# A change to a kernel

A Trainium2 kernel in Tile for eight cores. Each change is traced through the code before it is run; then its result is given, and at the end why.

## The reference

~~~python
import numpy as np
import jax
import jax.numpy as jnp
def _softmax(x, axis=-1):
    return jax.nn.softmax(x, axis=axis)
def _gelu(x):
    return jax.nn.gelu(x, approximate=True)
def _silu(x):
    return jax.nn.silu(x)
def _sigmoid(x):
    return jax.nn.sigmoid(x)
def _layernorm(x, axis=-1, eps=1e-05):
    m = jnp.mean(x, axis=axis, keepdims=True)
    v = jnp.var(x, axis=axis, keepdims=True)
    return (x - m) / jnp.sqrt(v + eps)
def _scatter_add(tgt, idx, src, axis=0):
    return tgt.at[idx].add(src)
def _segment_sum(src, seg, n):
    return jax.ops.segment_sum(src, seg, n)
kernel_name = 'mk_decoder_preln_d1_seqx_r8_1ecade'
def setup_float32(seed: int=0):
    np.random.seed(seed)
    _w = jnp.asarray
    def _rec_inputs():
        import jax
        import jax.numpy as jnp
        _rk = jax.random.key(0)
        x = -0.000125 + 0.9999 * jax.random.normal(jax.random.fold_in(_rk, 1), (2, 256, 128), jnp.float32)
        _lenS = 256 - jax.random.randint(jax.random.fold_in(_rk, 7), (2,), 0, max(1, 256 // 4) + 1, jnp.int32)
        _lenS2 = 512 - jax.random.randint(jax.random.fold_in(_rk, 8), (2,), 0, max(1, 512 // 4) + 1, jnp.int32)
        _ctx_1024P = jax.random.normal(jax.random.fold_in(_rk, 11), (2, 16, 128), jnp.float32)
        _ctx_1024c = jax.random.dirichlet(jax.random.fold_in(_rk, 511), 0.3 * jnp.ones((16,), jnp.float32), (2, 512))
        _ctx_1024t = jnp.einsum('bsk,bkd->bsd', _ctx_1024c, _ctx_1024P)
        _ctx_1024t = _ctx_1024t * jax.lax.rsqrt(jnp.mean(jnp.square(_ctx_1024t)) + 1e-12) * 0.953939
        ctx_1024 = 0.00222621 + 0.99962 * (_ctx_1024t + 0.3 * jax.random.normal(jax.random.fold_in(_rk, 611), (2, 512, 128), jnp.float32))
        return (x, ctx_1024)
    x, ctx_1024 = _rec_inputs()
    def _L0_attn_setup():
        import jax, jax.numpy as jnp
        import numpy as np
        B, P, D = (8, 128, 128)
        H, N = (16, 64)
        key = jax.random.key(0)
        k1, k2, k3 = jax.random.split(key, 3)
        inputs = jax.random.normal(k1, (B, P, D), dtype=jnp.float32)
        w_qkv = jax.random.normal(k2, (H, 3, D, N), dtype=jnp.float32) * 0.05
        w_o = jax.random.normal(k3, (N * H, D), dtype=jnp.float32) * 0.05
        return {'inputs': inputs, 'w_qkv': w_qkv, 'w_o': w_o}
    _L0_attn_all = _L0_attn_setup()
    _L0_attn_in = {k: v for k, v in _L0_attn_all.items() if k in ('w_qkv', 'w_o')}
    del _L0_attn_all
    def _L0_xattn_setup():
        import jax, jax.numpy as jnp
        import numpy as np
        key = jax.random.key(0)
        k1, k2 = jax.random.split(key)
        B, T, K, D = (8, 512, 64, 128)
        X = jax.random.normal(k1, (B, T, D), dtype=jnp.float32)
        C = jax.random.normal(k2, (B, K, D), dtype=jnp.float32)
        sim_alpha = jnp.ones((1,), dtype=jnp.float32)
        sim_beta = jnp.zeros((1,), dtype=jnp.float32)
        return {'X': X, 'C': C, 'sim_alpha': sim_alpha, 'sim_beta': sim_beta}
    _L0_xattn_all = _L0_xattn_setup()
    _L0_xattn_in = {k: v for k, v in _L0_xattn_all.items() if k in ('sim_alpha', 'sim_beta')}
    del _L0_xattn_all
    def _L0_ffn_setup():
        import jax, jax.numpy as jnp
        import numpy as np
        from jax import lax
        D = 128
        H = 512
        E = 8
        TOPK = 2
        key = jax.random.key(0)
        ks = jax.random.split(key, 7)
        s = 0.02
        return {'x': jax.random.normal(ks[0], (2, 256, D), dtype=jnp.float32), 'W1': jax.random.normal(ks[1], (E, D, H), dtype=jnp.float32) * s, 'b1': jnp.zeros((E, H), dtype=jnp.float32), 'W2': jax.random.normal(ks[2], (E, H, D), dtype=jnp.float32) * s, 'b2': jnp.zeros((E, D), dtype=jnp.float32), 'Wr': jax.random.normal(ks[3], (D, E), dtype=jnp.float32) * s, 'br': jnp.zeros((E,), dtype=jnp.float32)}
    _L0_ffn_all = _L0_ffn_setup()
    _L0_ffn_in = {k: v for k, v in _L0_ffn_all.items() if k in ('W1', 'b1', 'W2', 'b2', 'Wr', 'br')}
    del _L0_ffn_all
    return {'x': x, 'ctx_1024': ctx_1024, 'L0_attn_w_qkv': _L0_attn_in['w_qkv'], 'L0_attn_w_o': _L0_attn_in['w_o'], 'L0_xattn_sim_alpha': _L0_xattn_in['sim_alpha'], 'L0_xattn_sim_beta': _L0_xattn_in['sim_beta'], 'L0_ffn_W1': _L0_ffn_in['W1'], 'L0_ffn_b1': _L0_ffn_in['b1'], 'L0_ffn_W2': _L0_ffn_in['W2'], 'L0_ffn_b2': _L0_ffn_in['b2'], 'L0_ffn_Wr': _L0_ffn_in['Wr'], 'L0_ffn_br': _L0_ffn_in['br']}
def reference_float32(x, ctx_1024, L0_attn_w_qkv, L0_attn_w_o, L0_xattn_sim_alpha, L0_xattn_sim_beta, L0_ffn_W1, L0_ffn_b1, L0_ffn_W2, L0_ffn_b2, L0_ffn_Wr, L0_ffn_br):
    import jax
    import jax.numpy as jnp
    def _L0_attn_ref(inputs, w_qkv, w_o):
        import jax, jax.numpy as jnp
        import numpy as np
        B, P, D = (8, 128, 128)
        H, N = (16, 64)
        proj = jnp.einsum('bpv,havn->bhapn', inputs, w_qkv)
        q = proj[:, :, 0]
        k = proj[:, :, 1]
        v = proj[:, :, 2]
        head_dim = q.shape[-1]
        scale = 1.0 / jnp.sqrt(jnp.asarray(head_dim, dtype=jnp.float32))
        scores = jnp.einsum('bhqn,bhkn->bhqk', q, k) * scale
        attn = jax.nn.softmax(scores, axis=-1)
        out = jnp.einsum('bhqk,bhkn->bhqn', attn, v)
        b, h, p, n = out.shape
        concat = out.transpose(0, 2, 1, 3).reshape(b, p, h * n)
        return jnp.einsum('bpi,ij->bpj', concat, w_o)
    def _L0_xattn_ref(X, C, sim_alpha, sim_beta):
        import jax, jax.numpy as jnp
        import numpy as np
        K = C.shape[1]
        sim = jax.nn.sigmoid(sim_beta + sim_alpha * jnp.einsum('bkd,btd->bkt', C, X))
        max_idx = jnp.argmax(sim, axis=1)
        mask = jax.nn.one_hot(max_idx, K, axis=1, dtype=sim.dtype)
        sim_out = sim * mask
        agg = jnp.einsum('bkt,btd->bkd', sim_out, X) + C
        denom = jnp.sum(mask, axis=-1, keepdims=True) + 1.0
        out_k = agg / denom
        out = jnp.einsum('bkt,bkd->btd', sim, out_k)
        return X + out
    def _L0_ffn_ref(x, W1, b1, W2, b2, Wr, br):
        import jax, jax.numpy as jnp
        import numpy as np
        from jax import lax
        D = 128
        H = 512
        E = 8
        TOPK = 2
        B, S, _ = x.shape
        xf = x.reshape(-1, D)
        logits = xf @ Wr + br
        topv, _ = lax.top_k(logits, TOPK)
        thresh = topv[:, TOPK - 1:TOPK]
        masked = jnp.where(logits >= thresh, logits, -jnp.inf)
        weights = jax.nn.softmax(masked, axis=-1)
        h = jax.nn.gelu(jnp.einsum('td,edh->eth', xf, W1) + b1[:, None, :], approximate=False)
        expert_out = jnp.einsum('eth,ehd->etd', h, W2) + b2[:, None, :]
        out = jnp.einsum('etd,te->td', expert_out, weights)
        return out.reshape(B, S, D)
    x = x + _L0_attn_ref(_layernorm(x, axis=-1), L0_attn_w_qkv, L0_attn_w_o)
    x = x + _L0_xattn_ref(_layernorm(x, axis=-1), ctx_1024, L0_xattn_sim_alpha, L0_xattn_sim_beta)
    x = x + _L0_ffn_ref(_layernorm(x, axis=-1), L0_ffn_W1, L0_ffn_b1, L0_ffn_W2, L0_ffn_b2, L0_ffn_Wr, L0_ffn_br)
    return x
_drawn_inputs = setup_float32
def setup_float32(seed=0):
    import zlib
    import numpy as np
    out = dict(_drawn_inputs(seed))
    spreads = {'L0_ffn_b1': (0.0, 2.0), 'L0_ffn_b2': (0.0, 2.0), 'L0_ffn_br': (0.0, 2.0)}
    factors = {'L0_ffn_W1': 8.0, 'L0_ffn_W2': 8.0, 'L0_ffn_Wr': 8.0}
    for name, (base, spread) in spreads.items():
        noise = np.random.default_rng([zlib.crc32(name.encode()), seed]).standard_normal(out[name].shape)
        drawn = base * np.exp(spread * noise) if base else spread * noise
        out[name] = jnp.asarray(drawn.astype(out[name].dtype))
    for name, factor in factors.items():
        out[name] = (out[name] * factor).astype(out[name].dtype)
    return out
def setup_inputs():
    return {k: jnp.asarray(v).astype(jnp.bfloat16) for k, v in setup_float32(0).items()}
def reference(**inputs):
    out = reference_float32(**{k: v.astype(jnp.float32) for k, v in inputs.items()})
    return jax.tree.map(lambda v: v.astype(jnp.bfloat16), out)
~~~

## The kernel

This version passes the check below. Lines that stand in the diff are not repeated here, as marked.

~~~python
import concourse.bass as bass
from concourse import mybir
from concourse.masks import make_identity
AF = mybir.ActivationFunctionType
# ... lines 5 to 12 stand in the diff
    return {
        "ctx_1024": ("core_a", None, None),
        "L0_attn_w_qkv": (("core_a", "core_b", "hbm"), None, None, None),
# ... lines 16 to 268 stand in the diff
~~~

## The check

Each version is built for the chip and then run in the instruction-level simulator with its race detector on. The run must end, and the outputs must be finite and agree with the reference within bounds. A version can fail by a data race, a semaphore race, a deadlock, NaN or inf, wrong values, a read of memory that it has not written, or a refusal by the build. The simulator fills memory that was never written with NaN and refuses most reads of bytes that still belong to an earlier tile. Tile gives a tile its slot at its first write; tiles of one tag take their slots in the order in which the code first writes them, while other ready work may be reordered; a deadlock over slots is found when the kernel is built.

## Change 1, to the kernel above

~~~diff
--- before.py
+++ after.py
@@ -5,8 +5,10 @@
 ALU = mybir.AluOpType
 AX = mybir.AxisListType
 BF = mybir.dt.bfloat16
+F16 = mybir.dt.float16
 F32 = mybir.dt.float32
 U16 = mybir.dt.uint16
+ET = mybir.EngineType
 GROUPS = [list(range(8))]
 GW = 144
 def input_shard_spec():
@@ -16,253 +18,381 @@
     }
 def kernel(tc, ins, outs):
     nc = tc.nc
-    out = outs[0]
+    with tc.sbuf_pool(name="sb", bufs=1) as sb, tc.psum_pool(name="ps", bufs=1) as ps:
+        with tc.manual_schedule(engines={ET.PE, ET.DVE, ET.Activation, ET.SP}):
+            body(tc, nc, sb, ps, ins, outs[0])
+def body(tc, nc, sb, ps, ins, out):
+    mm, act, vec = nc.tensor.matmul, nc.scalar.activation, nc.vector
     x, ctx = ins["x"], ins["ctx_1024"]
-    pid = nc.partition_id()
-    with tc.sbuf_pool(name="sb", bufs=1) as sb, tc.psum_pool(name="ps", bufs=1) as ps:
-        def psum(tag, shape, dtype, bufs):
-            return ps.tile(shape, dtype, tag=tag, bufs=bufs, name=tag)
-        xall = sb.tile([128, 4, 128], BF, name="xall")
-        nc.sync.dma_start(out=xall[:], in_=x[:, :, :].flatten().rearrange("(i p d) -> p i d", p=128, d=128))
-        wqkv = sb.tile([128, 3, 2, 64], BF, name="wqkv")
-        for h in range(2):
-            nc.scalar.dma_start(out=wqkv[:, :, h, :], in_=ins["L0_attn_w_qkv"][h, :, :, :].rearrange("a d n -> d a n"))
-        cr = sb.tile([128, 4, 129], BF, name="cr")
-        nc.sync.dma_start(out=cr[:, :, 0:128], in_=ctx[0, :, :].rearrange("(j p) d -> p j d", p=128))
-        ab = sb.tile([128, 2], BF, name="ab")
-        nc.scalar.dma_start(out=ab[:, 0:1], in_=ins["L0_xattn_sim_alpha"][:].unsqueeze(0).to_broadcast([128, 1]))
-        nc.scalar.dma_start(out=ab[:, 1:2], in_=ins["L0_xattn_sim_beta"][:].unsqueeze(0).to_broadcast([128, 1]))
-        wo = sb.tile([128, 8, 128], BF, name="wo")
-        nc.sync.dma_start(out=wo[:], in_=ins["L0_attn_w_o"][:, :].rearrange("(r p) d -> p r d", p=128))
-        xown = sb.tile([64, 128], BF, name="xown")
-        nc.sync.dma_start(out=xown[:], in_=x[:, :, :].rearrange("b t d -> (b t) d")[bass.ds(pid * 64, 64), :])
-        w1 = sb.tile([128, 8, 512], BF, name="w1")
-        nc.sync.dma_start(out=w1[:], in_=ins["L0_ffn_W1"][:, :, :].rearrange("e d h -> d e h"))
-        w2 = sb.tile([128, 8, 4, 128], BF, name="w2")
-        nc.sync.dma_start(out=w2[:], in_=ins["L0_ffn_W2"][:, :, :].rearrange("e (c p) d -> p e c d", p=128))
-        b1 = sb.tile([8, 4, 128], BF, name="b1")
-        for j in range(4):
-            nc.sync.dma_start(out=b1[:, j, :], in_=ins["L0_ffn_b1"][2 * j:2 * j + 2, :].rearrange("e (c h) -> (e c) h", c=4))
-        b2 = sb.tile([1, 1024], BF, name="b2")
-        nc.sync.dma_start(out=b2[:], in_=ins["L0_ffn_b2"][:, :].flatten().unsqueeze(0))
-        wr = sb.tile([128, 8], BF, name="wr")
-        nc.sync.dma_start(out=wr[:], in_=ins["L0_ffn_Wr"][:, :])
-        br = sb.tile([1, 8], BF, name="br")
-        nc.sync.dma_start(out=br[:], in_=ins["L0_ffn_br"][:].unsqueeze(0))
-        ident = sb.tile([128, 128], BF, name="ident")
-        make_identity(nc, ident[:])
-        ones = sb.tile([128, 64], BF, name="ones")
-        nc.gpsimd.memset(ones[:], 1.0)
-        nc.gpsimd.memset(cr[:, :, 128:129], 1.0)
-        npow = sb.tile([128, 4], F32, name="npow")
-        nc.gpsimd.memset(npow[:], -0.5)
-        ebase = sb.tile([64, 8], F32, name="ebase")
-        nc.gpsimd.memset(ebase[:], 2.718281828459045)
-        iot = sb.tile([64, 512], U16, name="iot")
-        nc.gpsimd.iota(iot[:], pattern=[[1, 512]], base=0, channel_multiplier=0)
-        ind = sb.tile([8, 8, 64], BF, name="ind")
-        nc.gpsimd.memset(ind[:], 0.0)
-        nc.gpsimd.affine_select(out=ind[:], in_=ind[:], compare_op=ALU.not_equal, fill=1.0, base=0,
-                                pattern=[[-1, 8], [0, 64]], channel_multiplier=1)
-        abf = sb.tile([128, 2], F32, name="abf")
-        nc.gpsimd.tensor_copy(out=abf[:], in_=ab[:])
-        def layernorm_stats(src, n, p, nm):
-            st = sb.tile([p, n, 6], F32, name=nm + "_st")
-            mv = sb.tile([p, n, 2], F32, name=nm + "_mv")
-            rs = sb.tile([p, n], F32, name=nm + "_rs")
-            for i in range(n):
-                nc.vector.bn_stats(out=st[:, i, :], in_=src[:, i, :])
-                nc.vector.bn_aggr(out=mv[:, i, :], in_=st[:, i, :])
-            ve = sb.tile([p, n], F32, name=nm + "_ve")
-            nc.vector.tensor_scalar(out=ve[:], in0=mv[:, :, 1], scalar1=1e-5, scalar2=None, op0=ALU.add)
-            nc.gpsimd.tensor_tensor(out=rs[:], in0=ve[:], in1=npow[0:p, 0:n], op=ALU.pow)
-            return mv, rs
-        mv, rs = layernorm_stats(xall, 4, 128, "ln1")
-        xn = sb.tile([128, 4, 128], BF, name="xn")
-        xnT = sb.tile([128, 512], BF, name="xnT")
-        tp = psum("g", [128, 512], BF, 2)
+    def bank(shape, dtype=F32):
+        return ps.tile(shape, dtype, tag="bank", bufs=8, name="bank")
+    def sbt(name, shape, dtype=F32, bufs=1):
+        return sb.tile(shape, dtype, name=name, tag=name, bufs=bufs)
+    xall = sbt("xall", [128, 2, 2, 128], BF)
+    nc.sync.dma_start(out=xall[:].rearrange("p b i d -> p b (i d)"),
+                      in_=x[:, :, :].rearrange("b (p i) d -> p b (i d)", i=2))
+    wqkv = sbt("wqkv", [128, 3, 2, 64], BF)
+    for h in range(2):
+        nc.sync.dma_start(out=wqkv[:, :, h, :], in_=ins["L0_attn_w_qkv"][h, :, :, :].rearrange("a d n -> d a n"))
+    cr = sbt("cr", [128, 4, 130], BF)
+    nc.sync.dma_start(out=cr[:, :, 0:128], in_=ctx[0, :, :].rearrange("(j p) d -> p j d", p=128))
+    pid_v = nc.vector.partition_id()
+    pid_p = nc.tensor.partition_id()
+    pid_s = nc.sync.partition_id()
+    xown = sbt("xown", [64, 128], BF)
+    nc.sync.dma_start(out=xown[:].unsqueeze(1),
+                      in_=x[:, :, :].rearrange("b (a i) d -> (b a) i d", i=2)[bass.ds((pid_s // 2) * 64, 64),
+                                                                              bass.ds(pid_s % 2, 1), :])
+    ab = sbt("ab", [128, 2], BF)
+    nc.sync.dma_start(out=ab[:, 0:1], in_=ins["L0_xattn_sim_alpha"][:].unsqueeze(0).to_broadcast([128, 1]))
+    nc.sync.dma_start(out=ab[:, 1:2], in_=ins["L0_xattn_sim_beta"][:].unsqueeze(0).to_broadcast([128, 1]))
+    wo = sbt("wo", [128, 8, 128], BF)
+    nc.sync.dma_start(out=wo[:], in_=ins["L0_attn_w_o"][:, :].rearrange("(r p) d -> p r d", p=128))
+    w1 = sbt("w1", [128, 8, 512], BF)
+    nc.sync.dma_start(out=w1[:], in_=ins["L0_ffn_W1"][:, :, :].rearrange("e d h -> d e h"))
+    w2 = sbt("w2", [128, 8, 4, 128], BF)
+    nc.sync.dma_start(out=w2[:].rearrange("p e c d -> p e (c d)"),
+                      in_=ins["L0_ffn_W2"][:, :, :].rearrange("e (p c) d -> p e (c d)", c=4))
+    b1 = sbt("b1", [2, 4, 512], BF)
+    nc.sync.dma_start(out=b1[:], in_=ins["L0_ffn_b1"][:, :].rearrange("(g j) h -> g j h", g=2))
+    b2 = sbt("b2", [2, 4, 128], BF)
+    nc.sync.dma_start(out=b2[:], in_=ins["L0_ffn_b2"][:, :].rearrange("(g j) d -> g j d", g=2))
+    wr = sbt("wr", [128, 8], BF)
+    nc.sync.dma_start(out=wr[:], in_=ins["L0_ffn_Wr"][:, :])
+    br = sbt("br", [1, 8], BF)
+    nc.sync.dma_start(out=br[:], in_=ins["L0_ffn_br"][:].unsqueeze(0))
+    ident = sbt("ident", [128, 128], BF)
+    vec.memset(ident[:], 0.0)
+    make_identity(nc, ident[:], nomemset=True)
+    eps = sbt("eps", [128, 1])
+    vec.memset(eps[:], 1e-5)
+    warm = sbt("warm", [128, 1])
+    act(out=warm[:], in_=eps[:], func=AF.Ln)
+    ones = sbt("ones", [1, 128], BF)
+    vec.memset(ones[:], 1.0)
+    odf = sbt("odf", [128, 128])
+    vec.memset(odf[:], 1.0 / 128.0)
+    npow = sbt("npow", [64, 1])
+    vec.memset(npow[:], -0.5)
+    vt = sbt("vt", [128, 4, 2, 66], BF)
+    vec.memset(vt[:, :, :, 64:66], 1.0)
+    ind = sbt("ind", [2, 2, 64], BF)
+    vec.memset(ind[:], 0.0)
+    iot = sbt("iot", [64, 512], F16)
+    nc.gpsimd.iota(iot[:], pattern=[[1, 512]], base=0, channel_multiplier=0, allow_small_or_imprecise_dtypes=True)
+    nc.gpsimd.affine_select(out=ind[:], in_=ind[:], compare_op=ALU.not_equal, fill=1.0, base=0,
+                            pattern=[[-1, 2], [0, 64]], channel_multiplier=1)
+    gp = sbt("gp", [64, GW], BF)
+    nc.gpsimd.memset(gp[:, 128:130], 1.0)
+    nc.gpsimd.memset(gp[:, 138:GW], 0.0)
+    nc.gpsimd.memset(cr[:, :, 128:130], 1.0)
+    abf = sbt("abf", [128, 4])
+    nc.gpsimd.tensor_scalar(out=abf[:, 0:1], in0=ab[:, 0:1], scalar1=-1.0, scalar2=None, op0=ALU.mult)
+    nc.gpsimd.tensor_scalar(out=abf[:, 1:2], in0=ab[:, 1:2], scalar1=-1.0, scalar2=None, op0=ALU.mult)
+    nc.gpsimd.tensor_scalar(out=abf[:, 2:3], in0=ab[:, 1:2], scalar1=0.5, scalar2=None, op0=ALU.mult)
+    nalpha, nbeta, hbeta = abf[:, 0:1], abf[:, 1:2], abf[:, 2:3]
+    st = sbt("st", [128, 2, 2, 6])
+    mv = sbt("mv", [128, 2, 2, 2])
+    rs = sbt("rs", [128, 2, 2])
+    lv = sbt("lv", [128, 2, 2])
+    for b in range(2):
+        for i in range(2):
+            vec.bn_stats(out=st[:, b, i, :], in_=xall[:, b, i, :])
+        for i in range(2):
+            vec.bn_aggr(out=mv[:, b, i, :], in_=st[:, b, i, :])
+        act(out=lv[:, b, :], in_=mv[:, b, :, 1], func=AF.Ln, bias=eps[:])
+        act(out=rs[:, b, :], in_=lv[:, b, :], func=AF.Exp, scale=-0.5)
+    xn = sbt("xn", [128, 2, 2, 128], BF)
+    xnT = sbt("xnT", [128, 2, 256], BF)
+    tps = []
+    for b in range(2):
+        tp = bank([128, 2, 2, 64], BF)
+        tps.append(tp)
+        for i in range(2):
+            vec.tensor_scalar(out=xn[:, b, i, :], in0=xall[:, b, i, :], scalar1=mv[:, b, i, 0:1],
+                              scalar2=rs[:, b, i:i + 1], op0=ALU.subtract, op1=ALU.mult)
+            nc.tensor.transpose(tp[:, :, i, :], xn[:, b, i, :], ident[:])
+    w3 = wqkv[:].rearrange("d a h n -> d a (h n)")
+    qT = sbt("qT", [128, 2, 256], BF)
+    kT = sbt("kT", [128, 2, 256], BF)
+    S, ST, PT, OP, QK, VP = {}, {}, {}, {}, {}, {}
+    def xt_evac(b):
+        nc.scalar.copy(out=xnT[:, b, :], in_=tps[b][:].rearrange("p h i t -> p (h i t)"))
+    def qk(b):
+        QK[b] = bank([128, 2, 256])
+        mm(QK[b][:, 0, :], w3[:, 0, :], xnT[:, b, :], start=True, stop=True, skip_group_check=True)
+        mm(QK[b][:, 1, :], w3[:, 1, :], xnT[:, b, :], start=False, stop=True, skip_group_check=True)
+    def vproj(b):
+        VP[b] = bank([128, 2, 2, 64])
+        for i in range(2):
+            mm(VP[b][:, i, :, :], xnT[:, b, i * 128:i * 128 + 128], w3[:, 2, :], start=(i == 0), stop=True,
+               skip_group_check=True)
+    def s_mm(b, h):
+        S[b, h] = bank([128, 2, 256])
+        hp = slice(h * 64, h * 64 + 64)
+        for i in range(2):
+            mm(S[b, h][:, i, :], qT[hp, b, i * 128:i * 128 + 128], kT[hp, b, :], start=(i == 0), stop=True,
+               skip_group_check=True)
+    def st_mm(b, h):
+        ST[b, h] = bank([128, 2, 256])
+        hp = slice(h * 64, h * 64 + 64)
+        for i in range(2):
+            mm(ST[b, h][:, i, :], kT[hp, b, i * 128:i * 128 + 128], qT[hp, b, :], start=(i == 0), stop=False,
+               skip_group_check=True)
+    NM = {}
+    def smax(b, h):
+        NM[b, h] = sbt("nm", [128, 2], BF, bufs=4)
+        vec.tensor_reduce(out=NM[b, h][:], in_=S[b, h][:], axis=AX.X, op=ALU.max, negate=True)
+    def nm_mm(b, h):
+        for i in range(2):
+            mm(ST[b, h][:, :, i * 128:i * 128 + 128], NM[b, h][:, i:i + 1].to_broadcast([128, 128]),
+               ident[:].unsqueeze(1).to_broadcast([128, 2, 128]), start=False, stop=True, skip_group_check=True)
+    def pexp(b, h):
+        PT[b, h] = sbt("pT", [128, 2, 256], BF, bufs=4)
+        act(out=PT[b, h][:], in_=ST[b, h][:], func=AF.Exp)
+    def av(b, h):
+        if h == 0:
+            OP[b] = bank([128, 2, 2, 66])
+        for q in range(2):
+            for i in range(2):
+                mm(OP[b][:, q, h, 0:65], PT[b, h][:, i, q * 128:q * 128 + 128], vt[:, b * 2 + i, h, 0:65],
+                   start=(h == 0 and q == 0 and i == 0), stop=(i == 1), skip_group_check=True)
+    on = sbt("on", [128, 2, 2, 128], BF)
+    oT = sbt("oT", [128, 2, 256], BF)
+    TO = {}
+    def norm(b):
+        rc = sbt("rc", [128, 2, 2], bufs=2)
+        vec.reciprocal(out=rc[:], in_=OP[b][:, :, :, 64])
+        vec.tensor_tensor(out=on[:, b, :, :].rearrange("p q (h n) -> p (q h) n", h=2),
+                          in0=OP[b][:, :, :, 0:64].rearrange("p q h n -> p (q h) n"),
+                          in1=rc[:].rearrange("p q h -> p (q h)").unsqueeze(2).to_broadcast([128, 4, 64]), op=ALU.mult)
+    def otrans(b):
+        TO[b] = bank([128, 256], BF)
+        for q in range(2):
+            nc.tensor.transpose(TO[b][:, q * 128:q * 128 + 128], on[:, b, q, :], ident[:])
+    xt_evac(0)
+    qk(0)
+    vproj(0)
+    nc.scalar.mul(out=qT[:, 0, :], in_=QK[0][:, 0, :], mul=0.125)
+    vec.tensor_copy(out=kT[:, 0, :], in_=QK[0][:, 1, :])
+    xt_evac(1)
+    s_mm(0, 0)
+    s_mm(0, 1)
+    st_mm(0, 0)
+    smax(0, 0)
+    nc.scalar.copy(out=vt[:, 0:2, :, 0:64], in_=VP[0][:])
+    qk(1)
+    st_mm(0, 1)
+    vproj(1)
+    smax(0, 1)
+    nc.scalar.mul(out=qT[:, 1, :], in_=QK[1][:, 0, :], mul=0.125)
+    vec.tensor_copy(out=kT[:, 1, :], in_=QK[1][:, 1, :])
+    nm_mm(0, 0)
+    pexp(0, 0)
+    s_mm(1, 0)
+    nm_mm(0, 1)
+    s_mm(1, 1)
+    smax(1, 0)
+    pexp(0, 1)
+    nc.scalar.copy(out=vt[:, 2:4, :, 0:64], in_=VP[1][:])
+    st_mm(1, 0)
+    st_mm(1, 1)
+    av(0, 0)
+    smax(1, 1)
+    nm_mm(1, 0)
+    pexp(1, 0)
+    av(0, 1)
+    norm(0)
+    nm_mm(1, 1)
+    pexp(1, 1)
+    otrans(0)
+    av(1, 0)
+    nc.scalar.copy(out=oT[:, 0, :], in_=TO[0][:])
+    av(1, 1)
+    norm(1)
+    otrans(1)
+    nc.scalar.copy(out=oT[:, 1, :], in_=TO[1][:])
+    oR = sbt("oR", [128, 8, 64], BF)
+    with tc.collective(replica_groups=GROUPS, shared_outs=[oR[:]], sems=1) as cc:
+        n = cc.remote_dma_broadcast_einops(oR[:], oT[:].rearrange("p b (s t) -> p (b s) t", t=64),
+                                           remote_sem=cc.sems[0], rearrange="R p S f -> S p R f")
+        cc.wait_inc(cc.sems[0], n, acquire=[oR[:]])
+    ctp = bank([128, 512], BF)
+    for j in range(4):
+        nc.tensor.transpose(ctp[:, j * 128:(j + 1) * 128], cr[:, j, 0:128], ident[:])
+    cT = sbt("cT", [128, 512], BF)
+    nc.scalar.mul(out=cT[:], in_=ctp[:], mul=nalpha)
+    stk = sbt("stk", [128, 64], BF)
+    vec.tensor_tensor(out=stk[:], in0=ident[:, 0:64], in1=ident[:, 64:128], op=ALU.add)
+    x1T = bank([128, 64])
+    mm(x1T[:], xown[:], ident[0:64, 0:64], start=True, stop=False)
+    for r in range(8):
+        mm(x1T[:], wo[:, r, :], oR[:, r, :], start=False, stop=(r == 7))
+    x1Tf = sbt("x1Tf", [128, 64])
+    vec.tensor_copy(out=x1Tf[:], in_=x1T[:])
+    sqf = sbt("sqf", [128, 64])
+    act(out=sqf[:], in_=x1T[:], func=AF.Square)
+    mb = bank([128, 64])
+    mm(mb[:], odf[:], x1Tf[:], start=True, stop=True)
+    ms = bank([64, 2])
+    mm(ms[:, 0:1], x1Tf[:], odf[:, 0:1], start=True, stop=True, skip_group_check=True)
+    mm(ms[:, 1:2], sqf[:], odf[:, 0:1], start=False, stop=True, skip_group_check=True)
+    x1c = sbt("x1c", [128, 64], BF)
+    vec.tensor_tensor(out=x1c[:], in0=x1Tf[:], in1=mb[:], op=ALU.subtract)
+    sp = bank([64, 512])
+    mm(sp[:], x1c[:], cT[:], start=True, stop=True)
+    m2 = sbt("m2", [64, 2])
+    vec.tensor_copy(out=m2[:], in_=ms[:])
+    nv = sbt("nv", [64, 1])
+    vec.scalar_tensor_tensor(out=nv[:], in0=m2[:, 0:1], scalar=m2[:, 0:1], in1=m2[:, 1:2], op0=ALU.mult,
+                             op1=ALU.subtract)
+    lv2 = sbt("lv2", [64, 1])
+    act(out=lv2[:], in_=nv[:], func=AF.Ln, bias=eps[0:64, :], scale=-1.0)
+    r2 = sbt("r2", [64, 1])
+    act(out=r2[:], in_=lv2[:], func=AF.Exp, scale=-0.5)
+    es = sbt("es", [64, 512])
+    act(out=es[:], in_=sp[:], func=AF.Exp, bias=nbeta[0:64, :], scale=r2[:])
+    x1p = bank([64, 128])
+    mm(x1p[:], ident[0:64, 0:64], xown[:], start=True, stop=False)
+    for r in range(8):
+        mm(x1p[:], oR[:, r, :], wo[:, r, :], start=False, stop=(r == 7))
+    xb = sbt("xb", [64, 128], BF)
+    vec.tensor_scalar(out=xb[:], in0=x1p[:], scalar1=m2[:, 0:1], scalar2=r2[:], op0=ALU.subtract, op1=ALU.mult)
+    xtp = bank([128, 64], BF)
+    nc.tensor.transpose(xtp[:], xb[:], ident[0:64, 0:64])
+    XT = sbt("XT", [128, 64], BF)
+    xx = sbt("xx", [64, 128])
+    us = sbt("us", [64, 512])
+    um = sbt("um", [64, 1])
+    vec.tensor_scalar(out=us[:], in0=es[:], scalar1=1.0, scalar2=3.0e38, op0=ALU.add, op1=ALU.min, accum_out=um[:])
+    mx = sbt("mx", [64, 1])
+    vec.reciprocal(out=mx[:], in_=um[:])
+    vec.max_index(out=gp[:, 130:138].bitcast(U16), in_max=um[:].to_broadcast([64, 8]), in_values=us[:])
+    nc.scalar.mul(out=gp[:, 0:128], in_=xb[:], mul=mx[:])
+    gR = sbt("gR", [64, 8, GW], BF)
+    with tc.collective(replica_groups=GROUPS, shared_outs=[gR[:]], sems=1) as cc:
+        n = cc.remote_dma_broadcast_einops(gR[:], gp[:], remote_sem=cc.sems[0], repeat="R p f -> S p R f")
+        cc.wait_inc(cc.sems[0], n, acquire=[gR[:]])
+    vec.tensor_copy(out=XT[:], in_=xtp[:])
+    vec.tensor_tensor(out=xx[:], in0=x1p[:], in1=xb[:], op=ALU.add)
+    stp = bank([128, 4, 64])
+    for j in range(4):
+        mm(stp[:, j, :], cT[:, j * 128:(j + 1) * 128], XT[:], start=(j == 0), stop=True, skip_group_check=True)
+    tnh = sbt("tnh", [128, 4, 64])
+    warm2 = sbt("warm2", [128, 1])
+    act(out=warm2[:], in_=eps[:], func=AF.Gelu)
+    act(out=tnh[:], in_=stp[:], func=AF.Tanh, bias=hbeta, scale=-0.5)
+    simT = sbt("simT", [128, 4, 64], BF)
+    vec.tensor_scalar(out=simT[:], in0=tnh[:], scalar1=0.5, scalar2=0.5, op0=ALU.mult, op1=ALU.add)
+    AG = []
+    for g in range(2):
+        ag = bank([128, 2, 256])
+        AG.append(ag)
+        for c in range(2):
+            mm(ag[:, c, 0:129], ident[:], cr[:, g * 2 + c, 0:129], start=(c == 0), stop=False, skip_group_check=True)
+    gB = gR[:].rearrange("p (b q) f -> p b q f", b=2)
+    ix = sbt("ix", [64, 4])
+    vec.tensor_copy(out=ix[:].unsqueeze(1), in_=gB[:, bass.ds(pid_v // 4, 1), :, 130].bitcast(U16))
+    mk = sbt("mk", [64, 4, 512], BF)
+    for i in range(4):
+        vec.tensor_scalar(out=mk[:, i, :], in0=iot[:], scalar1=ix[:, i:i + 1], scalar2=None, op0=ALU.is_equal)
+    ok = sbt("ok", [128, 4, 128], BF)
+    for g in range(2):
         for i in range(4):
-            nc.vector.tensor_scalar(out=xn[:, i, :], in0=xall[:, i, :], scalar1=mv[:, i, 0:1], scalar2=rs[:, i:i + 1],
-                                    op0=ALU.subtract, op1=ALU.mult)
-            nc.tensor.transpose(tp[:, i * 128:(i + 1) * 128], xn[:, i, :], ident[:])
-        for b in range(2):
-            nc.scalar.copy(out=xnT[:, b * 256:(b + 1) * 256], in_=tp[:, b * 256:(b + 1) * 256])
-        qT = sb.tile([128, 512], BF, name="qT")
-        kT = sb.tile([128, 512], BF, name="kT")
-        v = sb.tile([128, 4, 128], BF, name="v")
-        w3 = wqkv[:].rearrange("d a h n -> d a (h n)")
-        qp = psum("o", [128, 512], F32, 2)
-        kp = psum("o", [128, 512], F32, 2)
-        vp = psum("g", [128, 4, 128], F32, 2)
-        for b in range(2):
-            sl = slice(b * 256, b * 256 + 256)
-            nc.tensor.matmul(qp[:, sl], w3[:, 0, :], xnT[:, sl], start=(b == 0), stop=True, skip_group_check=True)
-            nc.tensor.matmul(kp[:, sl], w3[:, 1, :], xnT[:, sl], start=(b == 0), stop=True, skip_group_check=True)
-            nc.scalar.mul(out=qT[:, sl], in_=qp[:, sl], mul=0.125)
-            nc.vector.tensor_copy(out=kT[:, sl], in_=kp[:, sl])
-        for i in range(4):
-            nc.tensor.matmul(vp[:, i, :], xnT[:, i * 128:(i + 1) * 128], w3[:, 2, :], start=(i == 0), stop=True,
-                             skip_group_check=True)
-        nc.scalar.copy(out=v[:], in_=vp[:])
-        oT = sb.tile([128, 2, 256], BF, name="oT")
-        for b in range(2):
-            op = psum("o", [128, 2, 256], F32, 2)
-            for h in range(2):
-                hp = slice(h * 64, h * 64 + 64)
-                s = psum("a", [128, 2, 256], F32, 4)
-                st = psum("a", [128, 2, 256], F32, 4)
-                bs = b * 256
-                for i in range(2):
-                    nc.tensor.matmul(s[:, i, :], qT[hp, bs + i * 128:bs + i * 128 + 128], kT[hp, bs:bs + 256],
-                                     start=(i == 0), stop=True, skip_group_check=True)
-                for i in range(2):
-                    nc.tensor.matmul(st[:, i, :], kT[hp, bs + i * 128:bs + i * 128 + 128], qT[hp, bs:bs + 256],
-                                     start=(i == 0), stop=False, skip_group_check=True)
-                nm = sb.tile([128, 2], BF, name="nm", tag="nm", bufs=4)
-                nc.vector.tensor_reduce(out=nm[:], in_=s[:], axis=AX.X, op=ALU.max, negate=True)
-                for i in range(2):
-                    nc.tensor.matmul(st[:, :, i * 128:i * 128 + 128], nm[:, i:i + 1].to_broadcast([128, 128]),
-                                     ident[:].unsqueeze(1).to_broadcast([128, 2, 128]), start=False, stop=True,
-                                     skip_group_check=True)
-                pT = sb.tile([128, 2, 256], BF, name="pT", tag="pT", bufs=4)
-                nc.scalar.activation(out=pT[:], in_=st[:], func=AF.Exp)
-                for i in range(2):
-                    nc.tensor.matmul(op[hp, 0, :], v[:, b * 2 + i, hp], pT[:, i, :], start=(i == 0), stop=(i == 1),
-                                     skip_group_check=True)
-                for i in range(2):
-                    nc.tensor.matmul(op[hp, 1, :], ones[:], pT[:, i, :], start=False, stop=(i == 1),
-                                     skip_group_check=True)
-            rc = sb.tile([128, 256], F32, name="rc", tag="rc", bufs=2)
-            nc.vector.reciprocal(out=rc[:], in_=op[:, 1, :])
-            nc.vector.tensor_tensor(out=oT[:, b, :], in0=op[:, 0, :], in1=rc[:], op=ALU.mult)
-        oR = sb.tile([128, 8, 64], BF, name="oR")
-        oTs = oT[:].rearrange("p b (q t) -> p (b q) t", t=64)
-        with tc.collective(replica_groups=GROUPS, shared_outs=[oR[:]], sems=1) as cc:
-            n = cc.remote_dma_broadcast_einops(oR[:], oTs, remote_sem=cc.sems[0], rearrange="R p S f -> S p R f")
-            cc.wait_inc(cc.sems[0], n, acquire=[oR[:]])
-        cT = sb.tile([128, 512], BF, name="cT")
-        ctp = psum("g", [128, 512], BF, 2)
-        for j in range(4):
-            nc.tensor.transpose(ctp[:, j * 128:(j + 1) * 128], cr[:, j, 0:128], ident[:])
-        nc.vector.tensor_copy(out=cT[:], in_=ctp[:])
-        xp = psum("g", [64, 128], F32, 2)
-        for r in range(8):
-            nc.tensor.matmul(xp[:], oR[:, r, :], wo[:, r, :], start=(r == 0), stop=(r == 7))
-        x1 = sb.tile([64, 1, 128], F32, name="x1")
-        nc.vector.tensor_tensor(out=x1[:, 0, :], in0=xp[:], in1=xown[:], op=ALU.add)
-        mv2, rs2 = layernorm_stats(x1, 1, 64, "ln2")
-        xb = sb.tile([64, 128], BF, name="xb")
-        nc.vector.tensor_scalar(out=xb[:], in0=x1[:, 0, :], scalar1=mv2[:, 0, 0:1], scalar2=rs2[:, 0:1],
-                                op0=ALU.subtract, op1=ALU.mult)
-        xx = sb.tile([64, 128], F32, name="xx")
-        nc.gpsimd.tensor_tensor(out=xx[:], in0=x1[:, 0, :], in1=xb[:], op=ALU.add)
-        xtp = psum("g", [128, 64], BF, 2)
-        nc.tensor.transpose(xtp[:], xb[:], ident[0:64, 0:64])
-        xT = sb.tile([128, 64], BF, name="xT")
-        nc.vector.tensor_copy(out=xT[:], in_=xtp[:])
-        sp = psum("o", [64, 512], F32, 2)
-        nc.tensor.matmul(sp[:], xT[:], cT[:], start=True, stop=True)
-        sim = sb.tile([64, 512], F32, name="sim")
-        nc.scalar.activation(out=sim[:], in_=sp[:], func=AF.Sigmoid, bias=abf[0:64, 1:2], scale=abf[0:64, 0:1])
-        stp = psum("o", [128, 4, 64], F32, 2)
-        for j in range(4):
-            nc.tensor.matmul(stp[:, j, :], cT[:, j * 128:(j + 1) * 128], xT[:], start=(j == 0), stop=True,
-                             skip_group_check=True)
-        simT = sb.tile([128, 4, 64], BF, name="simT")
-        nc.scalar.activation(out=simT[:], in_=stp[:], func=AF.Sigmoid, bias=abf[:, 1:2], scale=abf[:, 0:1])
-        mx = sb.tile([64, 8], F32, name="mx")
-        nc.vector.max(out=mx[:], in_=sim[:])
-        gp = sb.tile([64, GW], BF, name="gp")
-        nc.vector.max_index(out=gp[:, 130:138].bitcast(U16), in_max=mx[:], in_values=sim[:])
-        nc.gpsimd.memset(gp[:, 128:130], 1.0)
-        nc.gpsimd.memset(gp[:, 138:GW], 0.0)
-        nc.vector.tensor_scalar(out=gp[:, 0:128], in0=xb[:], scalar1=mx[:, 0:1], scalar2=None, op0=ALU.mult)
-        gR = sb.tile([64, 8, GW], BF, name="gR")
-        with tc.collective(replica_groups=GROUPS, shared_outs=[gR[:]], sems=1) as cc:
-            n = cc.remote_dma_broadcast_einops(gR[:], gp[:], remote_sem=cc.sems[0], repeat="R p f -> S p R f")
-            cc.wait_inc(cc.sems[0], n, acquire=[gR[:]])
-        gO = sb.tile([64, 4, GW], BF, name="gO")
-        nc.vector.tensor_copy(out=gO[:].unsqueeze(1),
-                              in_=gR[:].rearrange("p (b q) f -> p b q f", b=2)[:, bass.ds(pid // 4, 1), :, :])
-        ix = sb.tile([64, 4], F32, name="ix")
-        nc.vector.tensor_copy(out=ix[:], in_=gO[:, :, 130].bitcast(U16))
-        mk = sb.tile([64, 4, 512], BF, name="mk")
-        for i in range(4):
-            nc.vector.tensor_scalar(out=mk[:, i, :], in0=iot[:], scalar1=ix[:, i:i + 1], scalar2=None, op0=ALU.is_equal)
-        ok = sb.tile([128, 4, 128], BF, name="ok")
-        for g in range(2):
-            ag = psum("a", [128, 2, 256], F32, 4)
             for c in range(2):
-                nc.tensor.matmul(ag[:, c, 0:129], ident[:], cr[:, g * 2 + c, :], start=(c == 0), stop=False,
-                                 skip_group_check=True)
-            for i in range(4):
-                for c in range(2):
-                    j = g * 2 + c
-                    nc.tensor.matmul(ag[:, c, 0:129], mk[:, i, j * 128:j * 128 + 128], gO[:, i, 0:129], start=False,
-                                     stop=(i == 3), skip_group_check=True)
-            rd = sb.tile([128, 2], F32, name="rd", tag="rd", bufs=2)
-            nc.vector.reciprocal(out=rd[:], in_=ag[:, :, 128])
-            nc.vector.tensor_tensor(out=ok[:, g * 2:g * 2 + 2, :], in0=ag[:, :, 0:128],
-                                    in1=rd[:].unsqueeze(2).to_broadcast([128, 2, 128]), op=ALU.mult)
-        x2p = psum("g", [64, 128], F32, 2)
-        for j in range(4):
-            nc.tensor.matmul(x2p[:], simT[:, j, :], ok[:, j, :], start=(j == 0), stop=(j == 3))
-        x2 = sb.tile([64, 1, 128], F32, name="x2")
-        nc.vector.tensor_tensor(out=x2[:, 0, :], in0=x2p[:], in1=xx[:], op=ALU.add)
-        mv3, rs3 = layernorm_stats(x2, 1, 64, "ln3")
-        x3 = sb.tile([64, 128], BF, name="x3")
-        nc.vector.tensor_scalar(out=x3[:], in0=x2[:, 0, :], scalar1=mv3[:, 0, 0:1], scalar2=rs3[:, 0:1],
-                                op0=ALU.subtract, op1=ALU.mult)
-        x3p = psum("g", [128, 64], BF, 2)
-        nc.tensor.transpose(x3p[:], x3[:], ident[0:64, 0:64])
-        x3T = sb.tile([128, 64], BF, name="x3T")
-        nc.vector.tensor_copy(out=x3T[:], in_=x3p[:])
-        lp = psum("g", [64, 8], F32, 2)
-        nc.tensor.matmul(lp[:], ones[0:1, :], br[:], start=True, stop=False)
-        nc.tensor.matmul(lp[:], x3T[:], wr[:], start=False, stop=True)
-        lg = sb.tile([64, 8], F32, name="lg")
-        nc.vector.tensor_copy(out=lg[:], in_=lp[:])
-        l8 = sb.tile([64, 8], F32, name="l8")
-        nc.vector.max(out=l8[:], in_=lg[:])
-        lz = sb.tile([64, 8], F32, name="lz")
-        nc.vector.tensor_scalar(out=lz[:], in0=lg[:], scalar1=l8[:, 0:1], scalar2=None, op0=ALU.subtract)
-        le = sb.tile([64, 8], F32, name="le")
-        nc.gpsimd.tensor_tensor(out=le[:], in0=ebase[:], in1=lz[:], op=ALU.pow)
-        lw = sb.tile([64, 8], F32, name="lw")
-        ls = sb.tile([64, 1], F32, name="ls")
-        nc.vector.scalar_tensor_tensor(out=lw[:], in0=lg[:], scalar=l8[:, 1:2], in1=le[:], op0=ALU.is_ge, op1=ALU.mult,
-                                       accum_out=ls[:])
-        lr = sb.tile([64, 1], F32, name="lr")
-        nc.vector.reciprocal(out=lr[:], in_=ls[:])
-        gw = sb.tile([64, 8], F32, name="gw")
-        nc.vector.tensor_scalar(out=gw[:], in0=lw[:], scalar1=lr[:], scalar2=None, op0=ALU.mult)
-        acc = [x2[:, 0, :]]
-        yo = sb.tile([64, 128], BF, name="yo")
-        eo = None
-        for j in range(4):
-            hp = psum("a", [128, 8, 64], F32, 4)
-            nc.tensor.matmul(hp[:], b1[:, j, :], ind[:], start=True, stop=False, skip_group_check=True)
-            for e in range(2):
-                for c in range(4):
-                    nc.tensor.matmul(hp[:, e * 4 + c, :], w1[:, j * 2 + e, c * 128:c * 128 + 128], x3T[:], start=False,
-                                     stop=True, skip_group_check=True)
-            hT = sb.tile([128, 8, 64], BF, name="hT", tag="hT", bufs=4)
-            nc.scalar.activation(out=hT[:], in_=hp[:], func=AF.Gelu)
-            if j % 2 == 0:
-                eo = psum("o", [64, 4, 128], F32, 2)
-                nc.tensor.matmul(eo[:], ones[0:1, :], b2[:, j * 256:j * 256 + 512], start=True, stop=False,
-                                 skip_group_check=True)
-            for e in range(2):
-                ee = j * 2 + e
-                for c in range(4):
-                    nc.tensor.matmul(eo[:, ee % 4, :], hT[:, e * 4 + c, :], w2[:, ee, c, :], start=False, stop=(c == 3),
-                                     skip_group_check=True)
-                dst = yo[:] if ee == 7 else sb.tile([64, 128], F32, name="acc", tag="acc", bufs=2)[:]
-                nc.vector.scalar_tensor_tensor(out=dst, in0=eo[:, ee % 4, :], scalar=gw[:, ee:ee + 1], in1=acc[-1],
-                                               op0=ALU.mult, op1=ALU.add)
-                acc.append(dst)
-        yR = sb.tile([64, 8, 128], BF, name="yR")
-        with tc.collective(replica_groups=GROUPS, shared_outs=[yR[:]], sems=1) as cc:
-            n = cc.remote_dma_broadcast_einops(yR[:], yo[:], remote_sem=cc.sems[0], repeat="R p f -> S p R f")
-            cc.wait_inc(cc.sems[0], n, acquire=[yR[:]])
-        nc.sync.dma_start(out=out[:, :, :].rearrange("b t d -> (b t) d").rearrange("(r p) d -> p r d", p=64), in_=yR[:])
+                j = g * 2 + c
+                mm(AG[g][:, c, 0:129], mk[:, i, j * 128:j * 128 + 128],
+                   gB[:, bass.ds(pid_p // 4, 1), i, 0:129], start=False, stop=(i == 3), skip_group_check=True)
+        rd = sbt("rd", [128, 2], bufs=2)
+        vec.reciprocal(out=rd[:], in_=AG[g][:, :, 128])
+        vec.tensor_tensor(out=ok[:, g * 2:g * 2 + 2, :], in0=AG[g][:, :, 0:128],
+                          in1=rd[:].unsqueeze(2).to_broadcast([128, 2, 128]), op=ALU.mult)
+    x2p = bank([64, 128])
+    for j in range(4):
+        mm(x2p[:], simT[:, j, :], ok[:, j, :], start=(j == 0), stop=(j == 3))
+    x2 = sbt("x2", [64, 128])
+    vec.tensor_tensor(out=x2[:], in0=x2p[:], in1=xx[:], op=ALU.add)
+    st3 = sbt("st3", [64, 6])
+    vec.bn_stats(out=st3[:], in_=x2[:])
+    mv3 = sbt("mv3", [64, 2])
+    vec.bn_aggr(out=mv3[:], in_=st3[:])
+    ve3 = sbt("ve3", [64, 1])
+    vec.tensor_scalar(out=ve3[:], in0=mv3[:, 1:2], scalar1=1e-5, scalar2=None, op0=ALU.add)
+    r3 = sbt("r3", [64, 1])
+    nc.gpsimd.tensor_tensor(out=r3[:], in0=ve3[:], in1=npow[:], op=ALU.pow)
+    x3 = sbt("x3", [64, 128], BF)
+    vec.tensor_scalar(out=x3[:], in0=x2[:], scalar1=mv3[:, 0:1], scalar2=r3[:], op0=ALU.subtract, op1=ALU.mult)
+    H, EO = [], []
+    for j in range(4):
+        hp = bank([128, 4, 2, 64])
+        H.append(hp)
+        for c in range(4):
+            mm(hp[:, c, :, :], b1[:, j, c::4], ind[:], start=(c == 0), stop=False, skip_group_check=True)
+    x3p = bank([128, 64], BF)
+    nc.tensor.transpose(x3p[:], x3[:], ident[0:64, 0:64])
+    x3T = sbt("x3T", [128, 2, 64], BF)
+    vec.tensor_copy(out=x3T[:], in_=x3p[:].unsqueeze(1).to_broadcast([128, 2, 64]))
+    for j in range(4):
+        for c in range(4):
+            for g in range(2):
+                mm(H[j][:, c, g, :], w1[:, g * 4 + j, c::4], x3T[:, 0, :], start=False, stop=True,
+                   skip_group_check=True)
+        if j == 0:
+            lp = bank([128, 8])
+            mm(lp[:], ones[:], br[:], start=True, stop=False)
+            mm(lp[:], x3T[:].rearrange("d g t -> d (g t)"), wr[:], start=False, stop=True)
+    HT = []
+    for j in range(4):
+        hT = sbt("hT", [128, 4, 2, 64], BF, bufs=4)
+        HT.append(hT)
+        act(out=hT[:], in_=H[j][:], func=AF.Gelu)
+        if j == 0:
+            lg = sbt("lg", [128, 8])
+            vec.tensor_copy(out=lg[:], in_=lp[:])
+            l8 = sbt("l8", [128, 8])
+            vec.max(out=l8[:], in_=lg[:])
+            lz = sbt("lz", [128, 8])
+            vec.tensor_scalar(out=lz[:], in0=lg[:], scalar1=l8[:, 0:1], scalar2=None, op0=ALU.subtract)
+            lt = sbt("lt", [128, 8])
+            act(out=lt[:], in_=lz[:], func=AF.Tanh, scale=0.5)
+    ld = sbt("ld", [128, 8])
+    vec.tensor_scalar(out=ld[:], in0=lt[:], scalar1=-1.0, scalar2=1.0, op0=ALU.mult, op1=ALU.add)
+    lr = sbt("lr", [128, 8])
+    vec.reciprocal(out=lr[:], in_=ld[:])
+    le = sbt("le", [128, 8])
+    vec.scalar_tensor_tensor(out=le[:], in0=lt[:], scalar=1.0, in1=lr[:], op0=ALU.add, op1=ALU.mult)
+    lw = sbt("lw", [128, 8])
+    ls = sbt("ls", [128, 1])
+    vec.scalar_tensor_tensor(out=lw[:], in0=lg[:], scalar=l8[:, 1:2], in1=le[:], op0=ALU.is_ge, op1=ALU.mult,
+                             accum_out=ls[:])
+    li = sbt("li", [128, 1])
+    vec.reciprocal(out=li[:], in_=ls[:])
+    gw = sbt("gw", [128, 4])
+    for g in range(2):
+        gs = slice(g * 64, g * 64 + 64)
+        vec.tensor_scalar(out=gw[gs, :], in0=lw[gs, g * 4:g * 4 + 4], scalar1=li[gs, :], scalar2=None, op0=ALU.mult)
+    acc = None
+    for j in range(4):
+        eo = bank([128, 128])
+        mm(eo[:], ind[:].rearrange("k g t -> k (g t)"), b2[:, j, :], start=True, stop=False, skip_group_check=True)
+        for c in range(4):
+            for g in range(2):
+                mm(eo[g * 64:g * 64 + 64, :], HT[j][:, c, g, :], w2[:, g * 4 + j, c, :], start=False, stop=(c == 3),
+                   skip_group_check=True)
+        new = sbt("accb", [128, 128], BF) if j == 3 else sbt("acc", [128, 128], bufs=3)
+        if j == 0:
+            vec.tensor_scalar(out=new[:], in0=eo[:], scalar1=gw[:, j:j + 1], scalar2=None, op0=ALU.mult)
+        else:
+            vec.scalar_tensor_tensor(out=new[:], in0=eo[:], scalar=gw[:, j:j + 1], in1=acc[:], op0=ALU.mult,
+                                     op1=ALU.add)
+        acc = new
+    fin = bank([64, 128])
+    mm(fin[:], stk[:], acc[:], start=True, stop=True)
+    yo = sbt("yo", [64, 128], BF)
+    vec.tensor_tensor(out=yo[:], in0=fin[:], in1=x2[:], op=ALU.add)
+    yR = sbt("yR", [64, 8, 128], BF)
+    with tc.collective(replica_groups=GROUPS, shared_outs=[yR[:]], sems=1) as cc:
+        n = cc.remote_dma_broadcast_einops(yR[:], yo[:], remote_sem=cc.sems[0], repeat="R p f -> S p R f")
+        cc.wait_inc(cc.sems[0], n, acquire=[yR[:]])
+    nc.sync.dma_start(out=out[:, :, :].rearrange("b (h p i) d -> p (b h) (i d)", h=2, p=64, i=2),
+                      in_=yR[:].rearrange("p (a i) d -> p a (i d)", i=2))
~~~

### Trace

1. Hunks in diff order.
 - Names: adds `F16` and `ET`.
 - Wrapper: `manual_schedule` over PE, DVE, Activation and SP; one PSUM tag `bank`, 8 buffers.
 - Loads: token order becomes `(p i)`; `xown`, `b1`, `b2` and `w2` get new layouts; constants change.
 - LN1 uses Ln/Exp; attention is interleaved by helpers, with row sums from a ones column in `vt`.
 - After `oR`: `x1T` and `x1p`, statistics by matmul, argmin of `us` in place of argmax of a sigmoid.
 - After `gR`: dynamic slices of `gB`, AG banks preloaded.
 - FFN: experts paired as `g*4+j` over two partition halves, tanh-based softmax, `stk` fold.
 - The output store takes the new token order.

2. Does the token order agree end to end? `xall[p,b,i]` holds token 2p+i. The transpose goes to `tp[:, :, i, :]`, so with p = h*64+t, xnT column h*128+i*64+t is token 2(h*64+t)+i. Block b*4+h*2+i goes to that core. For pid 5 (b=1, h=0, i=1), `xown` reads rows (5//2)*64 = 128..191 of `(b a)`, with i=1: batch 1, tokens 1,3,...,127. The store `(h p i)` puts yR slot 5 at a=2, i=1: batch 1, h=0, token 2p+1. Same tokens. Keys and values share the permutation, so the softmax sum is unaffected.

3. Is the strided transpose output legal? Its innermost runs are 64 bf16 elements, even and starting at byte offsets 0, 128, 256 and 384. The Trainium skill's PSUM page says 2-byte transposes write pairs as words and land correctly when runs are even and word-aligned. Both conditions hold.

4. Can eight banks be exhausted? In program order: tp0 and tp1 live (2); `xt_evac(0)` frees tp0; QK0 and VP0 make 3; the mul and copy free QK0; `xt_evac(1)` frees tp1; S00, S01, ST00 bring 4. `smax(0,0)` and the `vt` copy leave S01 and ST00; QK1, ST01, VP1 make 5. Then smax, evacuation and pexp drop it to 2 before S10. Late: four H, x3p and lp make 6, with AG, stp and x2p already released. In the last loop each `eo` is read before the next. The serial program order never holds 9, and every release precedes in that order; no cycle.

5. Do the start flags lose partial sums? QK: the first matmul starts, clearing the 2 KiB bank; the second has `start=False` on columns with clear bits and overwrites. OP: only h=0,q=0,i=0 starts; q=0,h=1 first writes clear columns, then i=1 adds. ST: i=0 starts, then i=1, then `nm_mm` adds to both halves. H: c=0 starts; c=1..3 overwrite their own columns; all w1 matmuls add. `eo`: the bias covers 128 partitions and 128 columns; both 64-partition halves add. AG: c=0 starts, c=1 overwrites, then mk terms add. `ms`: column 1 is written after column 0 started. All sums survive.

6. Row tiles in one bank? `s_mm(0,0)` uses rows 0..63 and `s_mm(0,1)` rows 64..127, but S00 and S01 are separate live tiles, hence separate banks. ST with h=1 is followed by a K=128 `nm_mm`, sharing those rows. Bias K=2 precedes K=128 sharing row group 0. No disjoint row tiles meet in a bank.

7. Attention reads: `vt[:, :, :, 64:66]` is memset to 1, `0:64` copied from VP before `av`; `av(0,0)` follows the copy of VP[0], `av(1,0)` the copy of VP[1]. OP column 64 is the row sum, which `norm` inverts after both heads.

8. LN2: `nv` = mean² − E[x²] = −var; Ln with scale −1 and bias eps, then Exp(−0.5·) gives the reciprocal root. `sp` = x1c·(−alpha c); Exp with scale r2 and bias −beta gives e^{−s}; `us` = 1+e^{−s}, so 1/us is the sigmoid. Spread of s is about 11, extremes near 55, well below 88 where exp overflows. fp32 saturation of `us` at 1 occurs as the sigmoid saturates at 1, so ties still take the first index.

9. Is `um` a minimum? `op1=ALU.min` with neutral scalar 3e38 and `accum_out`: a reduction by op1 yields the row minimum. The Trainium skill does not say which operation folds. Both named operands fit only that reading, yet no printed line proves it; a sum would match nothing in `us`.

10. `max_index` gets `um` repeated eight times. Only slot 130 is read into `ix`; 131..137 may hold a not-found code whose bf16 pattern could be NaN. Those columns travel by DMA but matmuls read `0:129`, and `ix` reads 130 as U16. No arithmetic consumes them. gp coverage: 0:128 ACT, 128:130 and 138:144 GpSimd, 130:138 DVE; 144 complete.

11. Dynamic operands: `gB[:, ds(pid_p // 4, 1), i, 0:129]` is [64,1,129] against output [128,129]; the old `eo[:]` [64,4,128] took a 2-D [1,512] operand, so unequal ranks were accepted there. PE and DVE each own a pid register. `iot` in F16 holds 0..511 exactly. AG column 128 is 1 plus the count.

12. cr columns 128:130 are GpSimd ones; only 128 is used. `abf[:, 3]` is never written and never read. `hbeta` = beta/2 and scale −0.5 on −alpha·s give tanh((alpha s+beta)/2), so `simT` is the sigmoid.

13. FFN: `b1[:, j, c::4]` and `w1[..., c::4]` pick h = 4m+c; `w2` stores row 4p+c. Expert g*4+j agrees in b1, w1, w2, b2 and `gw`. Router: z≤0, so `ld` lies in [1,2] and (1+t)/(1−t) = e^z. gw halves use partitions 0 and 64 in input, scalar and output alike. `stk` adds row t to t+64; x2 is added once.

14. PSUM operands: each two-input vector instruction has at most one (`OP` with `rc`, `mb` with `x1Tf`, `x1p` with `xb`, `fin` with `x2`). GpSimd touches only SBUF. The three collectives use distinct buffers, with `wait_inc(..., acquire=...)` before readers.

15. No printed line leads to a failure. The riskiest access is `max_index` on the broadcast `um`; its useful slot is closed by `ix` reading only column 130 and the matmuls only 0:129. The accumulation operation and the unused index slots remain uncertain. Forecast: it should pass.

Verdict before the run: it passes the check (chance of passing: 74 in 100).

### Result

The version produced NaN or inf.

~~~text
concourse.bass_interp.WorkerFailure: Worker process crashed during simulation: 5 (exit code 1), 6 (exit code 1)
Worker 5 raised bass_rust.NonfiniteError: gp_158 has 88 nan elements, 0.9548611111111112%
(The other workers' errors are in this exception's `raised`, and on stderr.)
~~~

## Trying a fix

Step 10 names the fault but dismisses it. On worker 5, `gp_158` has 88 NaN among 64 × 144 = 9216 elements (0.9548%): likely the unmatched repeats of `um` among slots 131 to 137. The finite check covers unused columns too, so `gp` must receive only slot 0.

~~~diff
--- before.py
+++ after.py
@@ -85,5 +85,5 @@
     gp = sbt("gp", [64, GW], BF)
     nc.gpsimd.memset(gp[:, 128:130], 1.0)
-    nc.gpsimd.memset(gp[:, 138:GW], 0.0)
+    nc.gpsimd.memset(gp[:, 131:GW], 0.0)
     nc.gpsimd.memset(cr[:, :, 128:130], 1.0)
     abf = sbt("abf", [128, 4])
@@ -268,5 +268,7 @@
     mx = sbt("mx", [64, 1])
     vec.reciprocal(out=mx[:], in_=um[:])
-    vec.max_index(out=gp[:, 130:138].bitcast(U16), in_max=um[:].to_broadcast([64, 8]), in_values=us[:])
+    mi = sbt("mi", [64, 8], U16)
+    vec.max_index(out=mi[:], in_max=um[:].to_broadcast([64, 8]), in_values=us[:])
+    vec.tensor_copy(out=gp[:, 130:131].bitcast(U16), in_=mi[:, 0:1])
     nc.scalar.mul(out=gp[:, 0:128], in_=xb[:], mul=mx[:])
     gR = sbt("gR", [64, 8, GW], BF)
~~~

Slot 0 holds the first match of the row minimum, at most 511, which is finite as bf16 bits. Missed repeats stay in the integer tile `mi`, and `gp` is still fully written: 0:128, 128:130, 130, 131:144. The new tile costs 16 bytes per partition. The remaining risks are a minimum that is missed even in slot 0, and a later fault that this stop hid, for instance in the paired expert matmuls. Chance of passing: 77 in 100.

The patched version passed the check.

The run confirms that slot 0 is finite in `gp` and that the outputs agree within bounds; no chip ran it. Of `gp`, only columns 131 to 137 get other values than before, so the NaN elements lay there. It does not test the unmatched repeats apart from the wider memset. The patch only quiets the check: `ix` and the matmuls get the same values as before. It adds a copy and gives up no part of the change. "must receive only slot 0" is too strong: eight real indices would do. "16 bytes" is data; the tile is padded to 32.

## Why change 1 failed

The deciding rule is the check's own entry, NaN or inf: the bf16 tile `gp` is tested as a whole. Before the change, `nc.vector.max` supplied eight values present in `sim`, so the indices, at most 511, were zero or tiny finite bf16 patterns.

On a chip (not run) only the checker objects: columns 131 to 137 travel as bytes, while `ix` reads column 130 and the matmuls read `0:129`.

The trace in hindsight. Step 10 reached the place and closed it wrongly with "No arithmetic consumes them". That assumed the check tests only consumed values or outputs, although it lists NaN or inf apart from wrong values. `gp` is declared `BF`, and `.bitcast(U16)` changes only the view of the write. One value broadcast to eight slots, against the eight sorted values of the old `mx`, showed the new exposure before the run.

Step 15 called that access the riskiest and closed it with the same argument. Step 8 noted that `us` saturates and ties, but did not carry this to the other seven slots. A repeat likely takes the next equal element, so rows with fewer than eight ties likely leave stray codes, at most 7 in each of 64 rows while slot 0 matches.

Step 9's doubt about `accum_out` is answered by the patched version: it keeps that line, puts slot 0 into `gp` and passes, so the minimum was found. The trace named no second fault. Step 4 overcounts once: `x3p` is read into `x3T` before `lp` is first written, so four H banks, `x3p` and `lp` hold at most 5 banks at a time, not 6. Its conclusion stands.

To carry over. When `max_index` is given one value broadcast to eight slots and writes through a U16 view into a bf16 tile, check what bits the unmatched slots leave there, since the finite check covers all the columns that travel by DMA, even columns that no arithmetic reads.
